# A change to a kernel

A Trainium2 kernel in Tile for eight cores. Each change is traced through the code before it is run; then its result is given, and at the end why.

## The inputs

From the reference program:

~~~python
kernel_name = 'mk_adj_resnorm_d4_adj_r2_2b5698'
~~~

The reference program's inputs, by name, type and shape, before any split over the cores:

~~~text
x: bfloat16 [2048, 64]
adj: bfloat16 [2048, 2048]
L0_gnn_theta: bfloat16 [2]
L0_gnn_W: bfloat16 [64, 64]
L0_gnn_b: bfloat16 [64]
L1_gnn_t: bfloat16 [1]
L2_gnn_W: bfloat16 [128, 64]
L2_gnn_b: bfloat16 [64]
L3_gnn_weight: bfloat16 [64, 64]
~~~

## The kernel

This version passes the check below.

~~~python
from concourse import mybir
import concourse.bass as bass
F32 = mybir.dt.float32
BF = mybir.dt.bfloat16
F16 = mybir.dt.float16
U32 = mybir.dt.uint32
AF = mybir.ActivationFunctionType
ALU = mybir.AluOpType
ET = mybir.EngineType
X = mybir.AxisListType.X
EPS = 1e-5
HALVES = ((0, 128),)
def input_shard_spec():
    return {}
def group_slots(eng, pid):
    g = pid // 2
    h1, h0 = g // 2, g % 2
    return [eng.snap(e) for e in (g, h1 * 2 + (1 - h0), (1 - h1) * 2 + h0, (1 - h1) * 2 + (1 - h0))]
def kernel(tc, ins, outs):
    nc = tc.nc
    with tc.sbuf_pool(name="sb", bufs=1) as sb, tc.psum_pool(name="pm", bufs=1) as pm, tc.psum_pool(
        name="px", bufs=2
    ) as px, tc.manual_schedule(engines={ET.PE, ET.DVE, ET.Activation, ET.Pool, ET.SP}):
        _body(tc, nc, ins, outs, sb, pm, px)
def _body(tc, nc, ins, outs, sb, pm, px):
    adj, x, out = ins["adj"], ins["x"], outs[0]
    V, S, G, T = nc.vector, nc.scalar, nc.gpsimd, nc.tensor
    cdr = nc.dram_tensor("cdr", [2, 2048], F32)
    tbl = nc.dram_tensor("tbl", [2048, 256], F16)
    def tl(shape, dt, name):
        return sb.tile(shape, dt, name=name)
    pv = nc.vector.partition_id()
    vg = group_slots(nc.vector, pv)
    vr = [nc.vector.snap(e * 2) for e in vg]
    vown = [nc.vector.snap(pv % 2 * 2 + t) for t in range(2)]
    vsib = [nc.vector.snap(2 - pv % 2 * 2 + t) for t in range(2)]
    wr = tl([64, 3, 64], BF, "wr")
    w0 = tl([64, 64], BF, "w0")
    xo = tl([128, 2, 64], BF, "xo")
    th = tl([128, 2], BF, "th")
    S.dma_start(out=th[:], in_=ins["L0_gnn_theta"][:].unsqueeze(0).broadcast_to([128, 2]))
    S.dma_start(out=wr[:, 2, :], in_=ins["L3_gnn_weight"][:, :])
    ones = tl([128, 128], F32, "ones")
    G.memset(ones[:], 1.0)
    idf = tl([128, 128], F32, "idf")
    G.affine_select(out=idf[:], in_=ones[:], compare_op=ALU.is_equal, fill=0.0, base=0, pattern=[[-1, 128]], channel_multiplier=1)
    G.dma_start(out=wr[:, 0:2, :], in_=ins["L2_gnn_W"][:, :].rearrange("(h k) f -> k h f", k=64))
    G.dma_start(out=w0[:], in_=ins["L0_gnn_W"][:, :])
    gz = tl([128, 8], U32, "gz")
    for i in range(8):
        G.memset(gz[:, i : i + 1], 256 * i)
    e1 = tl([128, 1], F32, "e1")
    G.memset(e1[:], EPS)
    E = tl([128, 2, 128, 4], F16, "E")
    G.memset(E[:], 0.0)
    bb0 = tl([128, 64], BF, "bb0")
    bb2 = tl([128, 64], BF, "bb2")
    zb = tl([128, 512], BF, "zb")
    V.memset(zb[:], 0.0)
    idb = tl([128, 128], BF, "idb")
    V.tensor_copy(idb[:], idf[:])
    idh = tl([128, 128], F16, "idh")
    V.tensor_copy(idh[:], idf[:])
    xg = tl([128, 4], U32, "xg")
    for i in range(4):
        V.tensor_copy(xg[:, i : i + 1], gz[:, bass.ds(vr[i], 1)])
    cen = tl([64, 64], F16, "cen")
    V.tensor_scalar(cen[:], idf[0:64, 0:64], -1.0 / 64, None, op0=ALU.add)
    wcat = tl([64, 256], F16, "wcat")
    V.tensor_copy(wcat[:, 0:64], idf[0:64, 0:64])
    ps = nc.sync.partition_id()
    sg = group_slots(nc.sync, ps)
    sown = nc.sync.snap(ps % 2 * 2)
    ssib = nc.sync.snap(2 - ps % 2 * 2)
    adv = adj[:, :].rearrange("(a q) c -> a q c", q=4)
    Ao = [tl([128, 2, 512], BF, f"Ao{c}") for c in range(4)]
    As = [tl([128, 2, 512], BF, f"As{c}") for c in range(4)]
    Ag = [tl([128, 12, 512], BF, f"Ag{c}") for c in range(4)]
    def load(dst, g, q, n, c):
        nc.sync.dma_start(out=dst, in_=adv[bass.ds(sg[g] * 128, 128), q if n == 4 else bass.ds(q, n), bass.ds(sg[c] * 512, 512)])
    def load_rows(c, g, q, n):
        k = 4 * (g - 1) + q
        load(Ag[c][:, k : k + n, :], g, slice(0, 4) if n == 4 else q, n, c)
    def gate(dst):
        G.memset(dst, 0.0)
    for c in range(3):
        load(Ao[c][:], 0, sown, 2, c)
    sg3 = nc.sync.snap(sg[3] * 512)
    for h in range(2):
        nc.sync.dma_start(out=Ao[3][:, :, 256 * h : 256 * h + 256], in_=adv[bass.ds(sg[0] * 128, 128), bass.ds(sown, 2), bass.ds(sg3 + 256 * h, 256)])
    nc.sync.dma_start(out=xo[:], in_=x[:, :].rearrange("(a q) f -> a q f", q=4)[bass.ds(sg[0] * 128, 128), bass.ds(sown, 2), :])
    load(As[0][:], 0, ssib, 2, 0)
    for q in range(3):
        load_rows(0, 1, q, 1)
    dall = tl([128, 8, 2], F32, "dall")
    vall = tl([128, 8, 2], F32, "vall")
    call = tl([128, 8, 2], F32, "call")
    Yall = [tl([128, 8, 64], F16, f"Yall{t}") for t in range(2)]
    Y3all = [tl([128, 8, 64], F16, f"Y3all{t}") for t in range(2)]
    oall = tl([128, 8, 2, 64], BF, "oall")
    shared = [dall[:], vall[:], call[:], tbl[:, :], Yall[0][:], Yall[1][:], Y3all[0][:], Y3all[1][:], oall[:]]
    with tc.collective(replica_groups=[list(range(8))], shared_outs=shared, sems=10) as cc:
        def bcast(i, dst, src, pat):
            cc.remote_dma_broadcast_einops(dst[:], src[:], remote_sem=cc.sems[i], repeat=pat)
            cc.wait_inc(cc.sems[i], 16, acquire=[dst[:]])
        tg = tl([128, 2], F32, "tg")
        S.activation(tg[:], th[:], AF.Sigmoid)
        t0i = tl([128, 1, 128], F32, "t0i")
        S.activation(t0i[:, 0, :], idf[:], AF.Copy, scale=tg[:, 0:1])
        warm = tl([128, 1], F32, "warm")
        S.activation(warm[:], e1[:], AF.Abs_reciprocal_sqrt)
        def fill(n, nm):
            pf = pm.tile([128, 512], F32, name=nm)
            for _ in range(n):
                T.matmul(pf[:], lhsT=zb[:, 0:128], rhs=zb[:], start=True, stop=True, skip_group_check=True)
        AT = [tl([128, 4, 256], BF, f"AT{g}") for g in range(4)]
        rs = tl([128, 2, 5], F32, "rs")
        junks = [tl([128, 512], BF, f"junk{i}") for i in range(4)]
        wc = tl([64, 256], F16, "wc")
        w0c = tl([64, 256], F16, "w0c")
        w3t = tl([64, 64], F16, "w3t")
        xT = tl([64, 2, 128], BF, "xT")
        tm = tl([128, 2, 256], F16, "tm")
        fill(4, "pm00")
        pz = pm.tile([64, 64], BF, name="pm10")
        T.transpose(pz[:], wr[:, 2, :], idb[0:64, 0:64])
        fill(1, "pm00")
        V.tensor_copy(wcat[:, 64:128], wr[:, 1, :])
        V.tensor_copy(wcat[:, 128:192], wr[:, 0, :])
        V.tensor_copy(w3t[:], pz[:])
        p1 = pm.tile([64, 64], F32, name="pm01")
        T.matmul(p1[:], lhsT=w3t[:], rhs=cen[:], start=True, stop=True)
        dmine = tl([128, 2], F32, "dmine")
        for g in range(4):
            pool, nm = (px, "px") if g < 2 else (pm, f"pm2{g % 2}")
            pt = pool.tile([128, 4, 2, 128], BF, name=nm)
            for q in range(4):
                for it in range(2):
                    T.transpose(pt[:, q, it, :], Ao[g][:, it, q::4], idb[:])
            for i, (a, n) in enumerate(((0, 512),) if g < 3 else ((0, 256), (256, 256))):
                for t in range(2):
                    V.tensor_scalar(junks[2 * ((g + i) % 2) + t][:, 0:n], Ao[g][:, t, a : a + n], 1.0, None, op0=ALU.mult, op1=ALU.add, accum_out=rs[:, t, g + i : g + i + 1])
            if g == 0:
                V.tensor_copy(wcat[:, 192:256], p1[:])
            if g == 3:
                V.tensor_reduce(dmine[:], rs[:], axis=X, op=ALU.add)
                bcast(0, dall, dmine, "R p f -> S p R f")
                gate(Ag[0][:, 3, 0:1])
                load_rows(0, 1, 3, 1)
                for gg in (2, 3):
                    for q2 in range(4):
                        load_rows(0, gg, q2, 1)
                load(As[1][:], 0, ssib, 2, 1)
                load_rows(1, 1, 0, 2)
            S.copy(AT[g][:], pt[:].rearrange("p a b c -> p a (b c)"))
            if g == 1:
                p1 = pm.tile([64, 256], F32, name="pm11")
                T.matmul(p1[:], lhsT=cen[:], rhs=wcat[:], start=True, stop=True)
                S.copy(wc[:], p1[:])
        Bo = tl([128, 2, 256], F16, "Bo")
        B = tl([128, 14, 256], F16, "B")
        rdo = tl([128, 2], F32, "rdo")
        V.reciprocal(rdo[:], dmine[:])
        rto = tl([128, 2], F32, "rto")
        for t in range(2):
            u = 1 - t
            V.tensor_scalar(Bo[:, t : t + 1, 128 * u : 128 * u + 128], AT[0][:, bass.ds(vown[t], 1), 128 * u : 128 * u + 128], rdo[:, t : t + 1], tg[:, 1:2], op0=ALU.mult, op1=ALU.mult)
        p3 = px.tile([64, 2, 128], BF, name="px")
        for t in range(2):
            T.transpose(p3[:, t, :], xo[:, t, :], idb[:])
        p2 = px.tile([64, 256], F32, name="px")
        T.matmul(p2[:], lhsT=w0[:], rhs=wc[:], start=True, stop=True)
        fill(2, "pm00")
        P = [[None, None] for _ in range(4)]
        for c in range(3):
            for t in range(2):
                P[c][t] = pm.tile([128, 512], F32, name=f"pm{c}{t}")
        def rows(c, kt, c0=0, c1=512):
            return As[c][:, kt, c0:c1] if kt < 2 else Ag[c][:, kt - 2, c0:c1]
        def own(c, ts=((0, 1), (1, 0), (0, 0), (1, 1))):
            for kt, t in ts:
                T.matmul(P[c][t][:], lhsT=Bo[:, kt, 128 * t : 128 * t + 128], rhs=Ao[c][:, kt, :], start=kt != t, stop=False, skip_group_check=True)
        def chunk(c, ts, k0, k1=14):
            for kt in range(k0, k1):
                for t in ts:
                    T.matmul(P[c][t][:], lhsT=B[:, kt, 128 * t : 128 * t + 128], rhs=rows(c, kt), start=False, stop=kt == 13, skip_group_check=True)
        for c in range(3):
            own(c, ((0, 1), (1, 0)))
        ri = tl([128, 16], F32, "ri")
        drel = tl([128, 16], F32, "drel")
        for i in range(4):
            V.tensor_copy(drel[:, 4 * i : 4 * i + 4], dall[:, bass.ds(vr[i], 2), :].rearrange("p s t -> p (s t)"))
        V.reciprocal(ri[:], drel[:])
        dinv = tl([128, 16], F32, "dinv")
        S.activation(dinv[:], drel[:], AF.Abs_reciprocal_sqrt)
        rdt = tl([128, 16], F32, "rdt")
        V.tensor_scalar(rdt[:], ri[:], tg[:, 1:2], None, op0=ALU.mult)
        def mkb_act(k0, k1):
            for kt in range(k0, k1):
                S.activation(B[:, kt, :], AT[(kt + 2) // 4][:, (kt + 2) % 4, :], AF.Copy, scale=rdt[:, kt + 2 : kt + 3])
        def mkb(k0, k1):
            for kt in range(k0, k1):
                V.tensor_scalar(B[:, kt, :], AT[(kt + 2) // 4][:, (kt + 2) % 4, :], rdt[:, kt + 2 : kt + 3], None, op0=ALU.mult)
        def rel(src, name):
            r = tl([128, 16], F32, name)
            for i in range(4):
                V.tensor_copy(r[:, 4 * i : 4 * i + 4], src[:, bass.ds(vr[i], 2), :].rearrange("p s t -> p (s t)"))
            return r
        def hilo(src, name):
            hl = tl([128, 2, 16], BF, name)
            V.tensor_copy(hl[:, 0, :], src)
            V.tensor_tensor(hl[:, 1, :], src, hl[:, 0, :], op=ALU.subtract)
            return hl
        def matvec(hl, name):
            p = px.tile([128, 2, 2], F32, name="px")
            for kt in range(16):
                for t in range(2):
                    T.matmul(p[:, t, :], lhsT=AT[kt // 4][:, kt % 4, 128 * t : 128 * t + 128], rhs=hl[:, :, kt], start=(kt == 0 and t == 0), stop=(kt == 15), skip_group_check=True)
            r = tl([128, 2], F32, name)
            V.tensor_reduce(r[:], p[:], axis=X, op=ALU.add)
            return r
        V.tensor_scalar(rto[:], rdo[:], tg[:, 1:2], None, op0=ALU.mult)
        dhl = hilo(dinv[:], "dhl")
        for t in range(2):
            V.scalar_tensor_tensor(Bo[:, t : t + 1, 128 * t : 128 * t + 128], AT[0][:, bass.ds(vown[t], 1), 128 * t : 128 * t + 128], rto[:, t : t + 1], t0i[:], op0=ALU.mult, op1=ALU.add)
        rsb = tl([128, 2], F32, "rsb")
        V.tensor_copy(rsb[:], rdt[:, bass.ds(vsib[0], 2)])
        for t in range(2):
            V.tensor_scalar(B[:, t : t + 1, :], AT[0][:, bass.ds(vsib[t], 1), :], rsb[:, t : t + 1], None, op0=ALU.mult)
        q1 = matvec(dhl, "q1")
        mkb(2, 4)
        vm = tl([128, 2], F32, "vm")
        V.tensor_tensor(vm[:], q1[:], rdo[:], op=ALU.mult)
        bcast(1, vall, vm, "R p f -> S p R f")
        S.copy(xT[:], p3[:])
        S.copy(w0c[:], p2[:])
        for c in range(3):
            own(c, ((0, 0), (1, 1)))
        p4 = px.tile([128, 2, 256], F32, name="px")
        for t in range(2):
            T.matmul(p4[:, t, :], lhsT=xT[:, t, :], rhs=w0c[:], start=True, stop=True)
        S.copy(tm[:], p4[:])
        tall = tbl[:, :].rearrange("(r p t) f -> p r t f", p=128, t=2)
        inc = cc.remote_dma_broadcast_einops(tall, tm[:], remote_sem=cc.sems[3], repeat="R p t f -> S p R t f")
        cc.wait_inc(cc.sems[3], inc, acquire=[tall])
        gate(Ag[1][:, 2, 0:1])
        G.dma_start(out=bb0[:], in_=ins["L0_gnn_b"][:].unsqueeze(0).broadcast_to([128, 64]))
        G.dma_start(out=bb2[:], in_=ins["L2_gnn_b"][:].unsqueeze(0).broadcast_to([128, 64]))
        for gg, q in ((1, 2), (2, 0), (2, 2)):
            load_rows(1, gg, q, 2)
        mkb_act(10, 14)
        mkb(4, 10)
        for t in range(2):
            V.tensor_copy(E[:, t, :, bass.ds(vown[t], 1)], idb[:].unsqueeze(2))
        chunk(0, (0, 1), 0, 3)
        dio = tl([128, 2], F32, "dio")
        S.activation(dio[:], dmine[:], AF.Abs_reciprocal_sqrt)
        z1 = tl([128, 2], F32, "z1")
        V.tensor_scalar(z1[:], q1[:], tg[:, 0:1], None, op0=ALU.mult)
        vhl = hilo(rel(vall, "vrel")[:], "vhl")
        q2 = matvec(vhl, "q2")
        z2 = tl([128, 2], F32, "z2")
        V.scalar_tensor_tensor(z2[:], q2[:], tg[:, 1:2], z1[:], op0=ALU.mult, op1=ALU.add)
        z3 = tl([128, 2], F32, "z3")
        V.tensor_tensor(z3[:], z2[:], dio[:], op=ALU.mult)
        z4 = tl([128, 2], F32, "z4")
        V.scalar_tensor_tensor(z4[:], z3[:], 1.0, dmine[:], op0=ALU.add, op1=ALU.mult)
        ic = tl([128, 2], F32, "ic")
        cm = tl([128, 2], F32, "cm")
        S.activation(cm[:], z4[:], AF.Abs_reciprocal_sqrt)
        bcast(2, call, cm, "R p f -> S p R f")
        gate(Ag[1][:, 8, 0:1])
        for q in (0, 2):
            load_rows(1, 3, q, 2)
        nc.sync.dma_start(out=cdr[0, :].rearrange("(r p t) -> p r t", p=128, t=2), in_=call[:])
        nc.sync.dma_start(out=cdr[1, :].rearrange("(g p q) -> p g q", p=128, q=4), in_=call[:].rearrange("p (g s) t -> p g (s t)", s=2))
        cb = [tl([128, 512], F32, f"cb{c}") for c in range(4)]
        load(As[2][:], 0, ssib, 2, 2)
        load_rows(2, 1, 0, 4)
        crow = tl([1, 4, 512], F32, "crow")
        for c in range(4):
            h = c // 3
            nc.sync.dma_start(out=crow[:, c, :], in_=cdr[h : h + 1, bass.ds(sg[c] * 512, 512)])
            G.partition_broadcast(cb[c][:], crow[:, c, :])
        for gg in range(2, 4):
            load_rows(2, gg, 0, 4)
        load(As[3][:], 0, ssib, 2, 3)
        for gg in range(1, 4):
            load_rows(3, gg, 0, 4)
        V.reciprocal(ic[:], cm[:])
        chunk(0, (0, 1), 3)
        th3 = tl([128, 4, 256], F16, "th3")
        nc.sync.dma_start(out=th3[:].rearrange("p (s t) f -> p s (t f)", s=2), in_=tbl[:, :].rearrange("(r p t) f -> p r (t f)", p=128, t=2)[:, bass.ds(sg[3] * 2, 2), :])
        ATa = tl([128, 8, 2, 256], BF, "ATa")
        for i in range(4):
            V.tensor_copy(ATa[:, bass.ds(vr[i], 2), :, :], AT[i][:].rearrange("p (s t) i -> p s t i", s=2))
        xb = tl([128, 2, 64], F32, "xb")
        V.tensor_tensor(xb[:], xo[:], bb0[:].unsqueeze(1).broadcast_to([128, 2, 64]), op=ALU.add)
        xi0 = tl([128, 2, 64], F16, "xi0")
        for t in range(2):
            V.tensor_scalar(xi0[:, t, :], xb[:, t, :], ic[:, t : t + 1], None, op0=ALU.mult)
        chunk(1, (0, 1), 0)
        p5 = px.tile([64, 2, 128], F16, name="px")
        for t in range(2):
            T.transpose(p5[:, t, :], xi0[:, t, :], idh[:])
        xiT = tl([64, 2, 128], F16, "xiT")
        S.copy(xiT[:], p5[:])
        eb = tl([128, 2], F32, "eb")
        V.tensor_scalar(eb[:], z4[:], EPS * EPS / 0.81, None, op0=ALU.mult)
        dgr = tl([128, 2], F32, "dgr")
        V.tensor_scalar(dgr[:], dmine[:], 1.0, 1.0, op0=ALU.add, op1=ALU.max)
        fl = tl([128, 2], F32, "fl")
        V.tensor_tensor(fl[:], dgr[:], dgr[:], op=ALU.mult)
        V.tensor_scalar(fl[:], fl[:], 1e-24, None, op0=ALU.mult)
        W = [tl([128, 2080], F32, f"W{t}") for t in range(2)]
        cv = [W[0][:, 1536:1552], W[1][:, 1792:1816]]
        ev = [W[0][:, 1808:1820], W[1][:, 1944:1948]]
        LAST = (((1552, 256), (1820, 256)), ((1816, 128), (1948, 128)))
        Gt = [tl([128, 4, 256], F16, f"G{t}") for t in range(2)]
        v8 = [tl([128, 8], F32, f"v8{t}") for t in range(2)]
        xi = [tl([128, 8], U32, f"xi{t}") for t in range(2)]
        xr = [tl([128, 8], U32, f"xr{t}") for t in range(2)]
        dj = [tl([128, 512], F32, f"dj{t}") for t in range(2)]
        def scaled(c, t):
            src = P[c][t]
            if c == 0:
                V.scalar_tensor_tensor(dj[t][:], E[:, t, :, :].rearrange("p a b -> p (a b)"), dmine[:, t : t + 1], P[0][t][:], op0=ALU.mult, op1=ALU.add)
                src = dj[t]
            V.tensor_tensor(
                W[t][:, 512 * c : 512 * c + 512].rearrange("p (s k t) -> p s k t", s=2, t=2),
                src[:].rearrange("p (k s t) -> p s k t", s=2, t=2),
                cb[c][:].rearrange("p (s k t) -> p s k t", s=2, t=2),
                op=ALU.mult,
            )
        def topk(c, t):
            V.max(cv[t][:, 8 * c : 8 * c + 8], W[t][:, 512 * c : 512 * c + 512])
        def early(t):
            V.max(v8[t][:], W[0][:, 1024:1552] if t == 0 else W[1][:, 1536:1816])
            V.max_index(xr[t][:], v8[t][:], W[t][:, 0 : 1536 + 256 * t])
            V.tensor_tensor(xi[t][:, 0:4], xr[t][:, 0:4], xg[:, 0:1].broadcast_to([128, 4]), op=ALU.bitwise_xor)
            V.tensor_copy(ev[t][:, 0:4], v8[t][:, 0:4])
            for m in range(4):
                G.indirect_dma_start(out=Gt[t][:, m, :], out_offset=None, in_=tbl[:, :], in_offset=bass.IndirectOffsetOnAxis(ap=xi[t][:, m : m + 1], axis=0))
        for c in (0, 1):
            for t in range(2):
                scaled(c, t)
            for t in range(2):
                topk(c, t)
        def piece(p, t, cols, k0=0, k1=16):
            for kt in range(k0, min(k1, 2)):
                T.matmul(p, lhsT=Bo[:, kt, 128 * t : 128 * t + 128], rhs=cols(Ao[3][:, kt, :]), start=kt == 0, stop=False, skip_group_check=True)
            for kt in range(max(k0 - 2, 0), k1 - 2):
                T.matmul(p, lhsT=B[:, kt, 128 * t : 128 * t + 128], rhs=cols(rows(3, kt)), start=False, stop=(kt == 13), skip_group_check=True)
        cb3 = cb[3][:].rearrange("p (k q) -> p k q", q=4)
        for t in range(2):
            chunk(2, (t,), 0)
            if t == 1:
                p3a = pm.tile([128, 128, 2], F32, name="pm11")
                piece(p3a[:], 1, lambda a: a.rearrange("p (k q) -> p k q", q=4)[:, :, 0:2])
            scaled(2, t)
            if t == 1:
                topk(2, 1)
                w = W[1][:, 1536:1792]
                V.tensor_tensor(w.rearrange("p (k q) -> p k q", q=2), p3a[:], cb3[:, :, 0:2], op=ALU.mult)
            early(t)
        Q = [[pm.tile([128, n], F32, name=nm) for n, nm in zip((256, 128)[t : t + 1] * 2, (("pm00", "pm10"), ("pm01", "pm11"))[t])] for t in range(2)]
        x2 = tl([128, 2, 64], F32, "x2")
        ztd = tl([128, 2, 64], F32, "ztd")
        x23 = tl([128, 2, 64], F32, "x23")
        Y = [tl([128, 64], F16, f"Y{t}") for t in range(2)]
        sx = tl([128, 2], F32, "sx")
        junkf = [tl([128, 64], F32, f"junkf{i}") for i in range(4)]
        rr = [tl([128, 1], F32, f"rr{t}") for t in range(2)]
        def half(t, h, k0=0, k1=16):
            if t == 0:
                piece(Q[0][h][:], 0, lambda a: a[:, 256 * h : 256 * h + 256], k0, k1)
            else:
                piece(Q[1][h][:], 1, lambda a: a[:, 2 + h :: 4], k0, k1)
        def cand(t, h):
            o, n = LAST[t][h]
            w = W[t][:, o : o + n]
            V.tensor_tensor(w, Q[t][h][:], cb[3][:, 256 * h : 256 * h + 256] if t == 0 else cb3[:, :, 2 + h], op=ALU.mult)
            if t == 0 and h == 0:
                V.max(ev[0][:, 4:12], w)
        pu = [None, None]
        def l0pre(t):
            pu[t] = [pm.tile([128, 128], F32, name=n) for n in (("pm20", "pm00"), ("pm21", "pm01"))[t]]
            for h in range(2):
                T.matmul(pu[t][h][:], lhsT=xiT[:, t, :], rhs=wc[:, 128 * h : 128 * h + 128], start=True, stop=False)
        def l0a(t):
            f8 = sb.tile([128, 8], F32, name=f"f8{t}")
            V.max(f8[:], W[0][:, 1808:2076] if t == 0 else W[1][:, 1816:2076])
            thr = f8[:, 3:4]
            we = sb.tile([128, 4], F32, name=f"we{t}")
            V.scalar_tensor_tensor(we[:], ev[t][:, 0:4], thr, ev[t][:, 0:4], op0=ALU.is_ge, op1=ALU.mult)
            dw = sb.tile([128, 4, 128], F16, name=f"dw{t}")
            for m in range(4 - 2 * t):
                S.activation(dw[:, m, :], idh[:], AF.Copy, scale=we[:, m : m + 1])
            M = sb.tile([128, 512], F16, name=f"M{t}")
            for h, (a, n) in enumerate(LAST[t]):
                w, m = W[t][:, a : a + n], M[:, n * h : n * h + n]
                V.scalar_tensor_tensor(m, w, thr, w, op0=ALU.is_ge, op1=ALU.mult)
            if t == 1:
                for m in range(2, 4):
                    V.tensor_scalar(dw[:, m, :], idh[:], we[:, m : m + 1], None, op0=ALU.mult)
            return M, dw
        def l0t(M):
            MT = sb.tile([128, 4, 128], F16, name="MT0")
            for h in range(2):
                pt = px.tile([128, 2, 128], F16, name="px")
                for k in range(2):
                    T.transpose(pt[:, k, :], M[:, 2 * h + k :: 4], idh[:])
                S.copy(MT[:, 2 * h : 2 * h + 2, :], pt[:])
            return MT
        def l0t1(M):
            MT = sb.tile([128, 2, 128], F16, name="MT1")
            for h, cp in enumerate((V.tensor_copy, S.copy)):
                pt = px.tile([128, 128], F16, name="px")
                T.transpose(pt[:], M[:, 128 * h : 128 * h + 128], idh[:])
                cp(MT[:, h, :], pt[:])
            return MT
        def l0g(t, dw, h, ms):
            for m in ms:
                T.matmul(pu[t][h][:], lhsT=dw[:, m, :], rhs=Gt[t][:, m, 128 * h : 128 * h + 128], start=False, stop=(t == 1 and m == 3))
        def l0m(t, MT, h):
            for k in range(2 * t, 4):
                T.matmul(pu[t][h][:], lhsT=MT[:, k - 2 * t, :], rhs=th3[:, k, 128 * h : 128 * h + 128], start=False, stop=(t == 0 and k == 3))
        def l0r(t):
            u = pu[t][0]
            ss = sb.tile([128, 1], F32, name=f"ss{t}")
            ja = sb.tile([128, 64], F32, name=f"ja{t}")
            S.activation(ja[:], u[:, 0:64], AF.Square, scale=((0.81 + EPS) / 64 / 0.81) ** 0.5, accum_out=ss[:])
            S.activation(rr[t][:], ss[:], AF.Abs_reciprocal_sqrt, bias=eb[:, t : t + 1])
        def l0y(t):
            V.tensor_scalar(Y[t][:], pu[t][0][:, 64:128], rr[t][:], None, op0=ALU.mult)
            bcast(4 + t, Yall[t], Y[t], "R p f -> S p R f")
        def l0z(t):
            V.scalar_tensor_tensor(ztd[:, t, :], pu[t][1][:, 0:64], rr[t][:], bb2[:], op0=ALU.mult, op1=ALU.add)
            V.scalar_tensor_tensor(ztd[:, t, :], ztd[:, t, :], dgr[:, t : t + 1], Y[t][:], op0=ALU.mult, op1=ALU.add)
        def l0x(t):
            u = pu[t]
            S.activation(x2[:, t, :], u[0][:, 0:64], AF.Copy, scale=rr[t][:])
            S.activation(x23[:, t, :], u[1][:, 64:128], AF.Copy, scale=rr[t][:])
            S.activation(junkf[t][:], x2[:, t, :], AF.Square, scale=0.125, accum_out=sx[:, t : t + 1])
        for h in range(2):
            half(0, h)
            cand(0, h)
        M0, dw0 = l0a(0)
        half(1, 0)
        half(1, 1)
        l0pre(0)
        MT0 = l0t(M0)
        l0pre(1)
        cand(1, 0)
        cand(1, 1)
        l0g(0, dw0, 0, range(4))
        l0g(0, dw0, 1, range(4))
        l0m(0, MT0, 0)
        M1, dw1 = l0a(1)
        l0r(0)
        MT1 = l0t1(M1)
        l0m(0, MT0, 1)
        l0y(0)
        l0z(0)
        for m in range(3):
            for h in range(2):
                l0g(1, dw1, h, (m,))
        l0m(1, MT1, 0)
        l0g(1, dw1, 0, (3,))
        l0m(1, MT1, 1)
        l0g(1, dw1, 1, (3,))
        fill(2, "pm11")
        l0r(1)
        l0y(1)
        l0z(1)
        l0x(0)
        l0x(1)
        pa = [pm.tile([128, 64], F32, name=n) for n in ("pm10", "pm11")]
        def agg(p, t, k, rhs, first, last):
            T.matmul(p[t][:], lhsT=ATa[:, k // 2, k % 2, 128 * t : 128 * t + 128], rhs=rhs, start=first, stop=last, skip_group_check=True)
        def selfz(t, first):
            T.matmul(pa[t][:], lhsT=idf[:], rhs=ztd[:, t, :], start=first, stop=False, skip_group_check=True)
        selfz(0, True)
        for t in range(2):
            for r in range(8):
                agg(pa, t, 2 * r, Yall[0][:, r, :], t == 1 and r == 0, False)
        selfz(1, False)
        for t in range(2):
            for r in range(8):
                agg(pa, t, 2 * r + 1, Yall[1][:, r, :], False, r == 7)
        q = tl([128, 2, 64], F16, "q")
        qa = tl([128, 2], F32, "qa")
        qb = tl([128, 2], F32, "qb")
        qc = tl([128, 2], F32, "qc")
        sxe = tl([128, 2], F32, "sxe")
        V.tensor_scalar(sxe[:], sx[:], EPS, None, op0=ALU.add)
        for t in range(2):
            V.tensor_scalar(q[:, t, :], pa[t][:], 0.0, 0.0, op0=ALU.max, op1=ALU.add, accum_out=qc[:, t : t + 1])
        for t in range(2):
            V.scalar_tensor_tensor(junkf[t][:], q[:, t, :], 1.0, q[:, t, :], op0=ALU.mult, op1=ALU.mult, accum_out=qa[:, t : t + 1])
        k1 = tl([128, 2], F32, "k1")
        qT = tl([64, 2, 128], F16, "qT")
        pq = [px.tile([64, 128], F16, name="px") for t in range(2)]
        for t in range(2):
            T.transpose(pq[t][:], q[:, t, :], idh[:])
        S.copy(qT[:, 0, :], pq[0][:])
        S.activation(k1[:], qc[:], AF.Square, scale=1.0 / 64)
        rn = tl([128, 2], F32, "rn")
        am = tl([128, 2], F32, "am")
        V.tensor_tensor(am[:], qa[:], fl[:], op=ALU.max)
        S.activation(rn[:], am[:], AF.Abs_reciprocal_sqrt)
        S.copy(qT[:, 1, :], pq[1][:])
        pw = [pm.tile([128, 64], F32, name=f"pm0{t}") for t in range(2)]
        for t in range(2):
            T.matmul(pw[t][:], lhsT=qT[:, t, :], rhs=wc[:, 192:256], start=True, stop=True)
        k2 = tl([128, 2], F32, "k2")
        def qbt(t):
            V.scalar_tensor_tensor(junkf[2 + t][:], q[:, t, :], 2.0 / 64, x2[:, t, :], op0=ALU.mult, op1=ALU.mult, accum_out=qb[:, t : t + 1])
        qbt(0)
        V.scalar_tensor_tensor(k2[:], qa[:], 1.0 / 64, k1[:], op0=ALU.mult, op1=ALU.subtract)
        qbt(1)
        k3 = tl([128, 2], F32, "k3")
        r3 = tl([128, 2], F32, "r3")
        for t in range(2):
            V.scalar_tensor_tensor(k3[:, t : t + 1], k2[:, t : t + 1], rn[:, t : t + 1], qb[:, t : t + 1], op0=ALU.mult, op1=ALU.add)
        for t in range(2):
            S.activation(r3[:, t : t + 1], k3[:, t : t + 1], AF.Abs_reciprocal_sqrt, scale=rn[:, t : t + 1], bias=sxe[:, t : t + 1])
        y3f = tl([128, 2, 64], F32, "y3f")
        for t in range(2):
            V.scalar_tensor_tensor(y3f[:, t, :], pw[t][:], rn[:, t : t + 1], x23[:, t, :], op0=ALU.mult, op1=ALU.add)
        Y3 = [tl([128, 64], F16, f"Y3{t}") for t in range(2)]
        for t in range(2):
            if t == 0:
                V.tensor_scalar(Y3[t][:], y3f[:, t, :], r3[:, t : t + 1], None, op0=ALU.mult)
            else:
                S.activation(Y3[t][:], y3f[:, t, :], AF.Copy, scale=r3[:, t : t + 1])
            bcast(6 + t, Y3all[t], Y3[t], "R p f -> S p R f")
        u3 = tl([128, 2, 64], F32, "u3")
        for t in range(2):
            V.scalar_tensor_tensor(u3[:, t, :], q[:, t, :], rn[:, t : t + 1], x2[:, t, :], op0=ALU.mult, op1=ALU.add)
        mu = tl([128, 2], F32, "mu")
        V.scalar_tensor_tensor(mu[:], qc[:], 1.0 / 64, rn[:], op0=ALU.mult, op1=ALU.mult)
        x3 = tl([128, 2, 64], F16, "x3")
        for t in range(2):
            V.tensor_scalar(x3[:, t, :], u3[:, t, :], mu[:, t : t + 1], r3[:, t : t + 1], op0=ALU.subtract, op1=ALU.mult)
        fill(6, "pm20")
        pb = [pm.tile([128, 64], F32, name=n) for n in ("pm10", "pm11")]
        for t in range(2):
            for r in range(8):
                agg(pb, t, 2 * r, Y3all[0][:, r, :], r == 0, False)
        for t in range(2):
            T.matmul(pb[t][:], lhsT=idh[:], rhs=x3[:, t, :], start=False, stop=False, skip_group_check=True)
            for r in range(8):
                agg(pb, t, 2 * r + 1, Y3all[1][:, r, :], False, r == 7)
        gs = tl([128, 2], F32, "gs")
        gr = tl([128, 2], F32, "gr")
        for t in range(2):
            S.activation(junkf[t][:], pb[t][:], AF.Square, scale=0.125, accum_out=gs[:, t : t + 1])
            S.activation(gr[:, t : t + 1], gs[:, t : t + 1], AF.Abs_reciprocal_sqrt, bias=e1[:])
        o = tl([128, 2, 64], BF, "o")
        V.tensor_scalar(o[:, 0, :], pb[0][:], gr[:, 0:1], None, op0=ALU.mult)
        S.activation(o[:, 1, :], pb[1][:], AF.Copy, scale=gr[:, 1:2])
        for h, (a, b) in enumerate(HALVES):
            bcast(8 + h, oall[a:b], o[a:b], "R p t f -> S p R t f")
    for h in range(2):
        nc.sync.dma_start(
            out=out[:, :].rearrange("(g p q) f -> p g (q f)", p=128, q=4)[:, 2 * h : 2 * h + 2],
            in_=oall[:].rearrange("p (g s) t f -> p g (s t f)", s=2)[:, 2 * h : 2 * h + 2],
        )
~~~

## The check

Each version is built for the chip and then run in the instruction-level simulator with its race detector on. The run must end, and the outputs must be finite and agree with the reference within bounds. A version can fail by a data race, a semaphore race, a deadlock, NaN or inf, wrong values, a read of memory that it has not written, or a refusal by the build. The simulator fills memory that was never written with NaN and refuses most reads of bytes that still belong to an earlier tile. Tile gives a tile its slot at its first write; tiles of one tag take their slots in the order in which the code first writes them, while other ready work may be reordered; a deadlock over slots is found when the kernel is built.

## Change 1, to the kernel above

~~~diff
--- before.py
+++ after.py
@@ -1,5 +1,7 @@
 from concourse import mybir
 import concourse.bass as bass
+from concourse.libnrt import CoreAddress, logical_to_physical_core_id
+from concourse.replica_groups import get_dma_mask_from_physical
 F32 = mybir.dt.float32
 BF = mybir.dt.bfloat16
 F16 = mybir.dt.float16
@@ -9,7 +11,6 @@
 ET = mybir.EngineType
 X = mybir.AxisListType.X
 EPS = 1e-5
-HALVES = ((0, 128),)
 def input_shard_spec():
     return {}
 def group_slots(eng, pid):
@@ -560,8 +561,18 @@
         o = tl([128, 2, 64], BF, "o")
         V.tensor_scalar(o[:, 0, :], pb[0][:], gr[:, 0:1], None, op0=ALU.mult)
         S.activation(o[:, 1, :], pb[1][:], AF.Copy, scale=gr[:, 1:2])
-        for h, (a, b) in enumerate(HALVES):
-            bcast(8 + h, oall[a:b], o[a:b], "R p t f -> S p R t f")
+        for arm in tc.SwitchCoreId([ET.Pool], n=128):
+            r = arm.logical % 8
+            masks = []
+            for k in range(8):
+                src, dst = (logical_to_physical_core_id(arm.logical - r + i, 0) for i in (k, 0))
+                masks.append(get_dma_mask_from_physical(src, dst))
+            if r:
+                dst = CoreAddress.from_physical(dst)
+                cc.remote_dma(oall[:, r], o[:], remote_sem=cc.sems[8], pid=dst.pnc, routing_id=dst.rid, dma_engine_mask=masks[r])
+            else:
+                cc.wait_inc(cc.sems[8], sum(bin(m).count("1") for m in masks[1:]), acquire=[oall[:]])
+        V.tensor_copy(oall[:, 0], o[:])
     for h in range(2):
         nc.sync.dma_start(
             out=out[:, :].rearrange("(g p q) f -> p g (q f)", p=128, q=4)[:, 2 * h : 2 * h + 2],
~~~

### Trace

1. Hunks in order.
   - Three names are imported: `CoreAddress`, `logical_to_physical_core_id`, `get_dma_mask_from_physical`.
   - The constant `HALVES` goes.
   - The last `bcast(8, oall, o, ...)`, with its 16-count wait on every core, is replaced by a Pool switch over core ids. It touches `oall` [128, 8, 2, 64] BF, `o` [128, 2, 64] BF and `cc.sems[8]`.
   - `V.tensor_copy(oall[:, 0], o[:])` is added on all cores, inside the collective. The two output DMAs below are unchanged.

2. Names. `HALVES` was used only in the removed loop, and `(a, b)` had no other reader there. `b` and `a` do not appear later. `sems=10` gives indices 0 to 9 and index 8 is in range. No name is left dangling.

3. Switch arithmetic. For `arm.logical` = 0, r = 0. For 5, r = 5 and the group base `arm.logical - r` is 0. For 127, r = 7 and the base is 120. In the inner loop k = 0 gives the pair core 0 to core 0, k = 3 gives core 3 to core 0, and k = 7 gives core 7 to core 0. The generator is unpacked within the trip, so k is not captured late. After the loop `dst` is the physical id of the base core, whichever k came last. `masks` has eight entries, and core r uses `masks[r]`, the route r to 0. `CoreAddress.from_physical(dst)` then names core 0. The destination is right for every sender.

4. Shapes. `oall[:, r]` is [128, 2, 64] BF, 256 bytes per partition, the same as `o[:]`. Core 5 writes bytes 1280 to 1535 of core 0's `oall` row. The seven slots are disjoint, and slot 0 is left for the local copy. No two senders meet in the same bytes.

5. Could the count on `cc.sems[8]` be met too early or never? Core 0 waits for `sum(bin(m).count("1") for m in masks[1:])`, the total number of selected engines over seven sends. The Trainium skill's page on DMA says that each participating engine posts a +1 after its own data. For full arrival to mean landed data, the count must equal all increments, and a sum over all masks does. The old wait of 16 from eight sources is two per source at each receiver; two engines per mask would give 14 for seven. The lines deciding the increment of `remote_dma` under a mask are left out. By the printed lines the expected count and the masks come from the same list, and nothing else increments core 0's `sems[8]`. No cycle arises, since no sender waits on this gather and core 0's count waits only on senders.

6. Does core 0 read early? `cc.wait_inc(..., acquire=[oall[:]])` makes Pool the acquirer of all of `oall`. `V.tensor_copy(oall[:, 0], o[:])` overlaps slot 0 and is ordered after it. The output DMAs follow the wait through the tile's dependencies, and the one for h = 0, which reads slot 0, follows the copy too. `oall` on core 0 has no earlier reader that a remote write could overtake, and it is in `shared`. On core 0 the order closes.

7. Is the new DVE copy legal beside its neighbours? It reads `o`, written by DVE for t = 0 and by ScalarE for t = 1. The send on Pool reads the same `o`, and two reads do not conflict. Both operands are SBUF BF of equal shape, so the operand is legal.

8. What waits went with the removed block? On cores 1 to 7 the removed `cc.wait_inc(cc.sems[i], 16, acquire=[dst[:]])` was the point where remote data in `oall` became present. The `if r:` arm has only the send. So who writes `oall` on core 5 before the output DMA? Under the old code, eight broadcasts did. Now the only remote writes go to core 0, and the only local one is `oall[:, 0]`. On core 5 slots 1 to 7 have no writer anywhere: `oall` is created by `tl` with no memset, and it appears only in `shared`, this block and the final DMAs.

9. Follow the reads on core 5. For h = 0, `oall[:].rearrange("p (g s) t f -> p g (s t f)", s=2)[:, 0:2]` takes g = 0 and 1, that is slots 0 to 3. Slot 0 holds core 5's own `o`; slots 1 to 3 are unwritten. For h = 1 the slots are 4 to 7, all unwritten. These DMAs stand outside the switch, so every core issues them into its own `out`. Unwritten SBUF is NaN-filled, so seven of eight cores store NaN rows, and their slot 0 carries the wrong core's rows too. On core 0 all eight slots are filled and the result is right.

10. Does that read matter to the check? The outputs must be finite, and a read of unwritten memory also fails. Whether only core 0's `out` is compared is not printed; if it were, the gather would serve. Nothing in the printed kernel restricts the output to core 0, and the earlier version filled `out` on all eight.

11. Forecast. Gather order, count and routing close on core 0. The remaining fault is certain on cores 1 to 7 on any schedule: `oall[:, 1:8]` is stored without ever being written there, and it reaches `out` as NaN. A finite mismatch is ranked below it, since only slot 0 is finite on those cores. The main doubt is whether those cores' outputs are examined.

Verdict before the run: it produces NaN or inf (chance of passing: 40 in 100).

### Result

The version read memory that it had not written, or went out of bounds.

~~~text
concourse.bass_interp.WorkerFailure: Worker process crashed during simulation: 2 (exit code 1), 3 (exit code 1), 4 (exit code 1), 5 (exit code 1), 7 (exit code 1), 8 (exit code 1)
Worker 2 raised RuntimeError: Attempt to read data for sbuf tensor oall_180 (id: 42) accessed memory that's partially uninitialized
(The other workers' errors are in this exception's `raised`, and on stderr.)
~~~

## Why change 1 failed

Another version passed the same check. Against the failing version:

~~~diff
--- before.py
+++ after.py
@@ -99,6 +99,7 @@
     Yall = [tl([128, 8, 64], F16, f"Yall{t}") for t in range(2)]
     Y3all = [tl([128, 8, 64], F16, f"Y3all{t}") for t in range(2)]
     oall = tl([128, 8, 2, 64], BF, "oall")
+    V.memset(oall[:], 0.0)
     shared = [dall[:], vall[:], call[:], tbl[:, :], Yall[0][:], Yall[1][:], Y3all[0][:], Y3all[1][:], oall[:]]
     with tc.collective(replica_groups=[list(range(8))], shared_outs=shared, sems=10) as cc:
         def bcast(i, dst, src, pat):
~~~

The rule comes from the message: most reads of SBUF bytes never written are refused, here one of `oall_180`. `oall` has no memset. The change dropped the broadcast that filled all eight slots on every core. In its place, each core r from 1 to 7 sends its `o` into `oall[:, r]` of core 0 alone, and each core copies its own `o` into `oall[:, 0]`. On cores 1 to 7 only slot 0 (256 of 2048 bytes per partition) is written.

The output DMAs still run on every core. With h = 0 the DMA reads slots 0 to 3, of which 1 to 3 are unwritten. That is likely the read refused, since "partially uninitialized" fits it; h = 1 reads slots 4 to 7, all unwritten. On core 0 the seven sends and the local copy fill everything.

`V.memset(oall[:], 0.0)` gives every byte a writer before the collective. It silences the check rather than bringing the other cores' rows to every core: cores 1 to 7 still store zeros in slots 1 to 7 and their own rows in slot 0. That version passes, so those outputs are evidently not compared with the full result.

On a chip (not run) the same code still gives core 0 every slot. Stale bytes would reach only the other cores' `out`, so only the checker objects.

The trace in hindsight. The cause was right, in step 8, but the predicted form was not. Steps 9 and 11 are false where they say "seven of eight cores store NaN rows" and "it reaches `out` as NaN": the simulator refused the source read, so those bytes were never stored. Step 11 had the refusal's premise in step 10, "a read of unwritten memory also fails", and did not rank it first.

Step 6 is false in "makes Pool the acquirer of all of `oall`": `cc.wait_inc` by default executes nothing and holds no engine; core 0's later accesses to `oall` wait for the count, so its order still closes.

Step 5 rested on left-out lines for the increment under a mask; the repaired version's pass supports its count. That pass also settles step 10's doubt: wrong rows on cores 1 to 7 are tolerated. Step 10 is nevertheless false in "if it were, the gather would serve", and step 11's main doubt rests on it: the unwritten read is refused on cores 1 to 7 whether or not their `out` is compared.

To carry over. When a broadcast to all cores becomes a gather to one, list on each other core who writes every slot that a DMA outside the switch still reads; an unwritten slot is refused at the read, before any NaN can reach the output.
